# Graph attention layer: masked softmax sums, residual add, row normalisation

A Trainium2 kernel in raw Bass, and a series of changes to it. Each change is traced through the code, then its result is given.

The kernel handles 4096 nodes as 32 tiles of 128 rows, taken in quads of four, with `c` as a tile's place in its quad. For each tile the ACT writes the signs of the scores, and the DVE turns adjacency and signs into a minus and a plus mask with `cast`, `combine`, `turn` and `plus`. The PE sums the tables `btv` under these masks into PSUM banks `2 * c` and `2 * c + 1`, and the ACT's `evacuate` copies them into `post` with the row factors `ac`. The DVE's `moments` then joins the sums, divides by the denominator, adds the rows of `xn` and takes the statistics; the Pool engine computes the reciprocal deviation, the ACT normalises, and the last quad is finished by special code. Counting semaphores such as `cast_done`, `comb_done`, `sums_made` and `sums_out`, mostly one increment per tile, order the engines, and a flag read at run time chooses between this path and a general one.

## The inputs

The reference program's inputs, by name, type and shape:

~~~text
x: float32 [4096, 128]
adj: int32 [4096, 4096]
L0_gnn_W: float32 [128, 128]
L0_gnn_w1: float32 [1, 128]
L0_gnn_b1: float32 [1]
L0_gnn_w2: float32 [1, 128]
L0_gnn_b2: float32 [1]
~~~

## The kernel

This version passes the check below. Parts that the changes do not touch are left out, as marked.

~~~python
from contextlib import ExitStack
import concourse.bass as bass
from concourse import mybir
ALU = mybir.AluOpType
ACT = mybir.ActivationFunctionType
F32 = mybir.dt.float32
F16 = mybir.dt.float16
BF16 = mybir.dt.bfloat16
FP8 = mybir.dt.float8e5
I32 = mybir.dt.int32
U32 = mybir.dt.uint32
I8 = mybir.dt.int8
AX_X = mybir.AxisListType.X
P = 128
SQ = 32
NEG_SLOPE = 0.01
NEG_INF = 1.0e9
EPS = 1.0e-5
SCALE = 64.0
LOW = 2048.0
TINY = 2.0 ** -60
F2_SPAN = 13.8
F_ABS = 31.0
X_MAX = 510.0
X_MIN = 0.25
EDGE = -68.0
MINUS = 0x3C3C3C3C
PLUS = 0x80808080
def gat_kernel(nc, x, adj, W, w1, b1, w2, b2, out):
    N, D = x.shape
    NT = N // P
    QT = 4
    NQ = NT // QT
    A = P // SQ
    JA = N // A
    NK = JA // SQ
    KB = 4
    NB = NK // KB
    G = P // SQ
    DV = D + 1
    BCH = 4
    CN = NK // BCH
    NXB = NK // KB
    TB = G * JA
# ... lines 45 to 50 left out
    with ExitStack() as ctx:
        def sb(name, shape, dt):
            return ctx.enter_context(nc.sbuf_tensor(name, shape, dt))
        def sem(name):
            return ctx.enter_context(nc.semaphore(name))
# ... lines 56 to 107 left out
        xt1 = sb("xt1", [P, 1], F32)
        xeps = sb("xeps", [P, DV], F32)
        ntot = sb("ntot", [P, QT, DV], F32)
        rec = sb("rec", [P, QT], F32)
        bns = sb("bns", [P, 2, QT, 6], F32)
        mv = sb("mv", [P, 2, QT, 2], F32)
        vpe = sb("vpe", [P, QT], F32)
        mhalf = sb("mhalf", [P, QT], F32)
        rstd = sb("rstd", [P, 2, QT], F32)
        nmr = sb("nmr", [P, 2, QT], F32)
        own = sb("own", [P, 4, QT], F32)
        rec_l, vpe_l, rstd_l, nmr_l = (own[:, i] for i in range(4))
        gnmax = sb("gnmax", [P, 1], F32)
        gden = sb("gden", [P, 1], F32)
        ps = ctx.enter_context(nc.psum_tensor("ps", [P, 8, 512], F32))
        STAT_BANK = (3, 7)
        FIRST = 2
        ORDER = (1, 0, 2, 3)
        w_in = sem("w_in")
        w12_in = sem("w12_in")
        brow_in = sem("brow_in")
        b12_made = sem("b12_made")
        b12_ready = sem("b12_ready")
        f2l_act = sem("f2l_act")
        gram_made = sem("gram_made")
# ... lines 133 to 173 left out
        hi_ready = [sem(f"hi_ready{m}") for m in range(2)]
        table_ready = [sem(f"table_ready{m}") for m in range(2)]
        xt1_ready = sem("xt1_ready")
        xsum_made = sem("xsum_made")
        xeps_ready = sem("xeps_ready")
        sign_ready = sem("sign_ready")
        cast_done = sem("cast_done")
        comb_done = sem("comb_done")
        turn_done = sem("turn_done")
        plus_ready = sem("plus_ready")
        minus_made = sem("minus_made")
        sums_made = sem("sums_made")
        sums_out = sem("sums_out")
        sums_added = sem("sums_added")
        low_lifted = sem("low_lifted")
        total_ready = sem("total_ready")
        rec_ready = sem("rec_ready")
        y_done = sem("y_done")
        bn_step = sem("bn_step")
        mv_ready = sem("mv_ready")
        pool_step = sem("pool_step")
        rstd_ready = sem("rstd_ready")
        out_ready = sem("out_ready")
        last_step = sem("last_step")
        last_var_ready = sem("last_var_ready")
# ... lines 199 to 220 left out
        def xl_chunk(h):
            return xl.rearrange("p (n d) -> p n d", n=NK)[:, h * CN:(h + 1) * CN, :]
        EARLY = 4
        AHEAD = 3
        block = ctx.enter_context(nc.Block())
        def fast(eng):
            eng.wait_ge(flag_ready, 1)
            return eng.value_load(flag[0:1, 0:1], min_val=0, max_val=1)
        def apart(eng):
            eng.sem_inc(steps_begun[eng.engine], 1)
        def load_x(eng, a, h):
            bs = slice(h * NB // BCH, (h + 1) * NB // BCH)
            eng.dma_start(xl[a * SQ:(a + 1) * SQ, :].rearrange("r (b n) -> r b n", b=NB)[:, bs],
                          x_cols[a][:, bs]).then_inc(xl_in[h], 16)
        def load_part(eng, t, c, a):
            dst = nat[a * SQ:(a + 1) * SQ, c, :].rearrange("s (g c) -> s g c", g=G)
            eng.dma_start(dst, adj_v[t, a]).then_inc(nat_in[c], 16)
        def store_end(eng, g):
            eng.dma_start(out_t[NT - 1, g], post[g * SQ:(g + 1) * SQ, 1, 0, QT - 1, 0:D]).then_inc(end_stored, 16)
        @block.sync
        def _(sp):
            def load_near(t, c):
                for a in range(A // 2):
                    load_part(sp, t, c, a)
            def load_tile(q, c):
                sp.wait_ge(cast_done, QT * q + c - QT + 1)
                apart(sp)
                load_near(QT * q + c, c)
# ... lines 249 to 257 left out
            with sp.If(go):
                def load_quad(q, first=0):
                    for c in range(first, QT):
                        load_tile(q, c)
# ... lines 262 to 264 left out
                with sp.Fori(2, NQ // 2) as turn:
                    load_quad(2 * turn)
                    load_quad(2 * turn + 1)
                sp.wait_ge(out_ready, NQ - 1)
                for g in range(G):
                    sp.dma_start(out_u[NQ // 2 - 1, g][:, 0:QT], ybt[g * SQ:(g + 1) * SQ, 0]).then_inc(last_stored, 16)
# ... lines 271 to 318 left out
            def load_rows(h):
                for g in range(G):
                    pool.dma_start(xn[g * SQ:(g + 1) * SQ, h * NT // 2:(h + 1) * NT // 2, :],
                                   x_h[h, g]).then_inc(xn_in, 16)
# ... lines 323 to 351 left out
                def rows(q, s):
                    pool.wait_ge(mv_ready, q + 1)
                    apart(pool)
                    pool.tensor_scalar(nmr[:, s], mv[:, s, :, 0], -1.0, None, ALU.mult)
                    pool.tensor_scalar(vpe[:, :], mv[:, s, :, 1], EPS, None, ALU.add).then_inc(pool_step, 1)
                    pool.wait_ge(pool_step, 2 * q + 1)
                    pool.tensor_tensor(rstd[:, s], vpe[:, :], mhalf[:, :], ALU.pow).then_inc(pool_step, 1)
                    pool.wait_ge(pool_step, 2 * q + 2)
                    pool.tensor_tensor(nmr[:, s], nmr[:, s], rstd[:, s], ALU.mult).then_inc(rstd_ready, 1)
                def store(u):
                    pool.wait_ge(out_ready, 2 * u + 2)
                    for g in range(G):
                        pool.dma_start(out_u[u, g], ybt[g * SQ:(g + 1) * SQ].rearrange("p s c d -> p (s c) d")
                                       ).then_inc(out_stored, 16)
# ... lines 366 to 392 left out
        def _(act):
# ... lines 394 to 401 left out
            def load_far(t, c):
                for a in range(A // 2, A):
                    load_part(act, t, c, a)
            def signs(t, c, between={}):
                for g in range(G):
                    ins = act.activation(sgn[:, c, g * JA:(g + 1) * JA], f2b[:, :], ACT.Sign,
                                         bias=nf1l[:, bass.ds(G * t + g, 1)], scale=-1.0)
                    if g in between:
                        between[g]()
                ins.then_inc(sign_ready, 1)
            def xT_out(b):
                act.wait_ge(x_turned, b + 1)
                act.activation(xT[:, b * 512:(b + 1) * 512], ps[:, 4 + b % 2, :], ACT.Copy,
                               accum_out=xt8[:, b:b + 1]).then_inc(xT_ready, 1)
            def f2_copy():
                act.wait_ge(f1_made, 1)
                act.activation(f2l[:, 0:KB], ps[:, 0, FIRST * KB:FIRST * KB + KB], ACT.Copy).then_inc(f2l_act, 1)
            def f2_sums(i, n0):
                act.wait_ge(xv_ready, i + 1)
                for n in range(n0, n0 + KB):
                    at = ((i - 1) * KB + n - n0) * D
                    ins = act.activation(junk[:, at:at + D], xv[:, n * D:(n + 1) * D], ACT.Copy,
                                         accum_out=f2l[:, n:n + 1])
                ins.then_inc(f2l_act, 1)
            def scales(m, src):
                act.wait_ge(exp_ready, 2 - m)
                act.activation(cs[:, m, :], src[:, :], ACT.Copy, scale=SCALE * LOW).then_inc(cs_ready[m], 1)
                act.activation(btv[m][:, :, D], src[:, :], ACT.Copy, scale=SCALE).then_inc(den_hi[m], 1)
            def scale_act(h):
                act.wait_ge(cs_ready[0], 1)
                act.wait_ge(table_ready[1], h + 1)
                for i in range(CN):
                    ins = act.activation(ybuf[:, h, i], xl_chunk(h)[:, i], ACT.Copy,
                                         scale=cs[:, 0, h * CN + i:h * CN + i + 1])
                ins.then_inc(y_act, 1)
            def scale_first():
                act.wait_ge(cs_ready[1], 1)
                for i in range(KB):
                    n = (BCH - 1) * CN + i
                    ins = act.activation(ybuf[:, BCH - 1, i], xl_chunk(BCH - 1)[:, i], ACT.Copy, scale=cs[:, 1, n:n + 1])
                ins.then_inc(y1_act, 1)
            def rows_out():
                act.wait_ge(nf1_made, 2)
                for g in range(G):
                    rows = slice(g * SQ, (g + 1) * SQ)
                    act.activation(f1n[rows, :], ps[rows, 6, 128:256].rearrange("p (t g) -> p t g", g=G)[:, :, g],
                                   ACT.Copy, scale=-1.0).then_inc(f1n_ready, 1)
                act.activation(nf1l[:, FIRST * KB:], ps[:, 6, 128 + FIRST * KB:256], ACT.Copy).then_inc(nf1l_ready, 1)
                act.wait_ge(xsum_made, 1)
                act.activation(xeps[:, 0:D], ps[:, 0, 0:D], ACT.Copy, scale=LOW * TINY / N).then_inc(xeps_ready, 1)
            def split_x(m, h):
                if m == 1:
                    act.wait_ge(y_ready[1], h + 1)
                    if h == BCH - 1:
                        act.wait_ge(y1_act, 1)
                elif h == 0:
                    act.wait_ge(y_act, 1)
                else:
                    act.wait_ge(y_ready[0], h)
                act.activation(btv[m][:, h * CN:(h + 1) * CN, 0:D], ybuf[:, h], ACT.Copy,
                               scale=1.0 / LOW).then_inc(hi_ready[m], 1)
            xT_out(0)
            load_far(0, 0)
# ... lines 465 to 471 left out
            act.wait_ge(nf1_made, 1)
            act.activation(nf1l[:, 0:FIRST * KB], ps[:, 6, 384:384 + FIRST * KB], ACT.Copy).then_inc(nf1l_ready, 1)
            xT_out(2)
            load_far(2, 2)
            act.wait_ge(f2l_ready, 4)
            act.wait_ge(f2l_act, 3)
            act.activation(de[:, :], f2l[:, :], ACT.Exp, scale=NEG_SLOPE).then_inc(exp_ready, 1)
            scales(1, de)
# ... lines 480 to 487 left out
            split_x(1, 1)
            act.wait_ge(nF2_ready, 1)
            act.activation(be[:, :], f2l[:, :], ACT.Exp, bias=nF2[:, 0:1]).then_inc(exp_ready, 1)
            scales(0, be)
            xT_out(6)
            split_x(1, 2)
            act.wait_ge(cast_done, 1)
            load_far(QT, 0)
            xT_out(7)
            split_x(1, 3)
            signs(1, 1)
            rows_out()
            act.wait_ge(nf1l_ready, 2)
            signs(2, 2)
            act.wait_ge(cast_done, 2)
            load_far(QT + 1, 1)
            split_x(0, 1)
            scale_act(0)
            split_x(0, 0)
            act.wait_ge(cast_done, 3)
            load_far(QT + 2, 2)
            signs(3, 3, between={1: lambda: split_x(0, 2), 2: lambda: split_x(0, 3)})
            act.wait_ge(ea_ready, 1)
            act.activation(ac[:, :, :], ea[:, :, :], ACT.Exp).then_inc(rows_ready, 1)
            act.wait_ge(rows_ready, 1)
            act.activation(ac[:, 0, :], ac[:, 0, :], ACT.Copy, scale=0.5).then_inc(rows_ready, 1)
            go = fast(act)
            with act.If(go):
                def ahead(q, c, n, loaded=False):
                    t, slot = QT * q + c + n, (c + n) % QT
                    act.wait_ge(comb_done, t - QT + 1)
                    if not loaded:
                        load_far(t, slot)
                    signs(t, slot)
                def evacuate(q, s, c):
                    act.wait_ge(sums_made, QT * q + c + 1)
                    if c == 0 and not (isinstance(q, int) and q < 2):
                        act.wait_ge(total_ready, q - 1)
                    for m in range(2):
                        ins = act.activation(post[:, s, m, c, :], ps[:, 2 * c + m, 0:2 * DV], ACT.Copy,
                                             scale=ac[:, m, bass.ds(QT * q + c, 1)])
                    ins.then_inc(sums_out, 1)
                def normalise(q, s):
                    act.wait_ge(rstd_ready, q + 1)
                    for c in range(QT):
                        ins = act.activation(ybt[:, s, c, :], ybt[:, s, c, :], ACT.Identity,
                                             bias=nmr[:, s, c:c + 1], scale=rstd[:, s, c:c + 1])
                    ins.then_inc(out_ready, 1)
                LEAD = 6
                def quad(q, s, leads=(LEAD,) * QT):
                    for c in range(QT):
                        if c < len(leads):
                            ahead(q, c, leads[c])
                        evacuate(q, s, c)
                        if c == 3 and not (isinstance(q, int) and q < 1):
                            normalise(q - 1, 1 - s)
                act.wait_ge(rows_ready, 2)
                ahead(0, 0, 4, True)
                act.wait_ge(cast_done, QT)
                load_far(QT + 3, 3)
                evacuate(0, 0, 0)
                ahead(0, 1, 4, True)
                evacuate(0, 0, 1)
                ahead(0, 2, 4, True)
                evacuate(0, 0, 2)
                ahead(0, 3, 4, True)
                ahead(0, 3, 5)
                evacuate(0, 0, 3)
                ahead(0, 3, 6)
                quad(1, 1)
                with act.Fori(1, NQ // 2 - 1) as turn:
                    quad(2 * turn, 0)
                    quad(2 * turn + 1, 1)
                quad(NQ - 2, 0, (LEAD,) * 2)
                def evacuate_minus(c):
                    t = NT - QT + c
                    act.wait_ge(minus_made, t - EARLY + 1)
                    act.activation(post[:, 1, 1, c, :], ps[:, 2 * c + 1, 0:2 * DV], ACT.Copy,
                                   scale=ac[:, 1, t:t + 1]).then_inc(sums_out, 1)
                def normalise_last(i, c, w):
                    act.wait_ge(last_scale_step, 2 * (i + 1))
                    for k in range(c, c + w):
                        rows = post[:, 1, 0, k, 0:D]
                        ins = act.activation(rows, rows, ACT.Identity, bias=nmr_l[:, k:k + 1],
                                             scale=rstd_l[:, k:k + 1])
                    ins.then_inc(last_ready, 1)
# ... lines 574 to 591 left out
        def _(dve):
            def f2_products(i, n0, n1, s0=None, between=None):
                w = n1 - n0
                s0 = n0 if s0 is None else s0
                dve.wait_ge(xl_in[n0 // CN], 16 * A)
                dve.tensor_tensor(xv.rearrange("p (n d) -> p n d", n=NK)[:, n0:n1, :],
                                  xl.rearrange("p (n d) -> p n d", n=NK)[:, n0:n1, :],
                                  vsb[:, None, 0:D].to_broadcast([P, w, D]), ALU.mult).then_inc(xv_ready, 1)
                if between:
                    between()
                dve.wait_ge(xv_ready, i + 1)
                dve.tensor_reduce(f2l[:, s0:n1], xv.rearrange("p (n d) -> p n d", n=NK)[:, s0:n1, :], AX_X,
                                  ALU.add).then_inc(f2l_ready, 1)
            def f2_rows():
                dve.transpose(f2b.rearrange("p (b r k) -> p b k r", r=SQ, k=KB),
                              f2l.rearrange("p (b k o) -> p b k o", k=KB, o=1).to_broadcast([P, NB, KB, SQ])
                              ).then_inc(f2b_ready, 1)
            def spread_f1(part, n0, n1, bank, at):
                w = n1 - n0
                dve.wait_ge(f1_made, part + 1)
                dve.scalar_tensor_tensor(out=f1s[:, :, n0:n1],
                                         in0=ps[:, bank, None, at:at + w].to_broadcast([P, A, w]),
                                         scalar=b12[:, 0:1],
                                         in1=same.rearrange("p (a s) -> p a s", a=A)[:, :, 0:1].to_broadcast([P, A, w]),
                                         op0=ALU.add, op1=ALU.mult).then_inc(f1s_ready, 1)
            def stat_max(j, c0, c1):
                w = c1 - c0
                dve.wait_ge(stat_turned, j + 1)
                dve.tensor_reduce(stmax[0:w, j:j + 1], ps[0:w, STAT_BANK[j], P:2 * P], AX_X,
                                  ALU.max).then_inc(stmax_ready, 1)
                dve.wait_ge(stmax_ready, j + 1)
                dve.tensor_scalar(stdiag[0:w, c0:c1], ident[0:w, 0:w], stmax[0:w, j:j + 1], None,
                                  ALU.mult).then_inc(diag_ready, 1)
            def stat_out(j, c0, c1):
                dve.wait_ge(gst_made, j + 1)
                dve.tensor_copy(gst[:, c0:c1], ps[:, STAT_BANK[j], 64 + c0:64 + c1]).then_inc(gst_ready, 1)
                dve.wait_ge(gst_ready, j + 1)
            def scale_x(m, h, i0=0):
                w = CN - i0
                dve.tensor_tensor(ybuf[:, h, i0:], xl_chunk(h)[:, i0:],
                                  cs[:, m, h * CN + i0:(h + 1) * CN, None].to_broadcast([P, w, D]),
                                  ALU.mult).then_inc(y_ready[m], 1)
            def low_x(m, h):
                part = slice(h * CN, (h + 1) * CN)
                dve.wait_ge(hi_ready[m], h + 1 if m else ORDER.index(h) + 1)
                dve.scalar_tensor_tensor(out=btv[m][:, part, DV:DV + D], in0=btv[m][:, part, 0:D], scalar=-LOW,
                                         in1=ybuf[:, h], op0=ALU.mult, op1=ALU.add).then_inc(table_ready[m], 1)
            def cast(t, c, q):
                dve.wait_ge(nat_in[c], 16 * A * (q + 1))
                dve.tensor_scalar(mn[:, c % 2], nat[:, c], 0, EDGE, ALU.is_gt, ALU.mult).then_inc(cast_done, 1)
            def combine(t, c):
                dve.wait_ge(cast_done, t + 1)
                dve.wait_ge(sign_ready, t + 1)
                dve.scalar_tensor_tensor(out=mn_w[c % 2], in0=sgn_w[c], scalar=MINUS, in1=mn_w[c % 2],
                                         op0=ALU.bitwise_xor, op1=ALU.bitwise_and).then_inc(comb_done, 1)
            def turn(t, c):
                dve.wait_ge(comb_done, t + 1)
                if not (isinstance(t, int) and t < QT):
                    dve.wait_ge(sums_made, t - QT + 1)
                dve.transpose(turned[c].rearrange("p (b g s) -> p g b s", b=NB, g=G),
                              mn_w[c % 2].rearrange("p (g b r) -> p g b r", g=G, b=NB)).then_inc(turn_done, 1)
            def plus(t, c):
                dve.wait_ge(turn_done, t + 1)
                dve.tensor_scalar(plus_w[c], turned[c], PLUS, 1, ALU.bitwise_and,
                                  ALU.logical_shift_right).then_inc(plus_ready, 1)
            dve.wait_ge(consts_ready, 1)
            dve.tensor_reduce(pick[:, :], ident.rearrange("p (a r) -> p r a", a=A), AX_X,
                              ALU.add).then_inc(pick_ready, 1)
            dve.wait_ge(pick_ready, 1)
            dve.tensor_scalar(alike.rearrange("p (c s) -> p c s", c=A), pick[:, None, :].to_broadcast([P, A, SQ]),
                              -1.0, None, ALU.mult).then_inc(alike_ready, 1)
            dve.wait_ge(w12_made, 1)
            dve.tensor_copy(w12[:, :], ps[:, 7, 256:258]).then_inc(w12_ready, 1)
            dve.wait_ge(v_made, 1)
            dve.tensor_copy(vsb[:, :], ps[:, 6, 0:D + 2]).then_inc(vsb_ready, 1)
            dve.wait_ge(vsb_ready, 1)
            f2_products(0, KB, CN)
            f2_products(1, CN, 2 * CN, CN + KB)
            f2_products(2, 2 * CN, 3 * CN, 2 * CN + KB)
            dve.wait_ge(consts_ready, 2)
            dve.wait_ge(b12_ready, 1)
            def first_f1():
                dve.wait_ge(f2l_act, 2)
                spread_f1(0, 0, FIRST * KB, 0, 0)
            f2_products(3, 3 * CN, 4 * CN, between=first_f1)
            dve.wait_ge(f2l_ready, 4)
            dve.wait_ge(f2l_act, 3)
            f2_rows()
            dve.tensor_reduce(stat[:, 0:1], f2l[:, :], AX_X, ALU.max)
            dve.tensor_reduce(stat[:, 1:2], f2l[:, :], AX_X, ALU.min, negate=True).then_inc(stat_ready, 1)
            dve.wait_ge(cs_ready[1], 1)
            scale_x(1, 0)
            scale_x(1, 1)
            stat_max(0, 0, 2)
            scale_x(1, 2)
            scale_x(1, 3, KB)
            stat_out(0, 0, 2)
            dve.tensor_scalar(nF2[:, :], gst[:, 0:1], -1.0, None, ALU.mult).then_inc(nF2_ready, 1)
            cast(0, 0, 0)
            combine(0, 0)
            low_x(1, 0)
            turn(0, 0)
            low_x(1, 1)
            low_x(1, 2)
            low_x(1, 3)
            spread_f1(1, FIRST * KB, NK, 7, 0)
            dve.wait_ge(xT_ready, NB)
            dve.tensor_reduce(xt1[:, :], xt8[:, :], AX_X, ALU.add).then_inc(xt1_ready, 1)
            cast(1, 1, 0)
            combine(1, 1)
            dve.wait_ge(f1n_ready, G)
# ... lines 703 to 727 left out
            turn(3, 3)
            plus(3, 3)
            go = fast(dve)
            with dve.If(go):
                def pair(u, q, h):
                    for t, c in [(2 * u + i, 2 * h + i) for i in range(2)]:
                        cast(t, c, q)
                        combine(t, c)
                        turn(t, c)
                        plus(t, c)
                def moments(q, s):
                    if isinstance(q, int) and q == 0:
                        dve.wait_ge(xeps_ready, 1)
                    dve.wait_ge(xn_in, (16 * G if q < 4 else 32 * G) if isinstance(q, int) else 8 * G * (q - s))
                    dve.wait_ge(sums_out, QT * (q + 1))
                    dve.tensor_tensor(post[:, s, 0], post[:, s, 0], post[:, s, 1], ALU.add).then_inc(sums_added, 1)
                    dve.wait_ge(sums_added, q + 1)
                    dve.tensor_tensor(post[:, s, 1, :, 0:DV], post[:, s, 0, :, DV:2 * DV],
                                      xeps[:, None, :].to_broadcast([P, QT, DV]), ALU.add).then_inc(low_lifted, 1)
                    dve.wait_ge(low_lifted, q + 1)
                    dve.scalar_tensor_tensor(out=ntot[:, :, :], in0=post[:, s, 1, :, 0:DV], scalar=1.0 / LOW,
                                             in1=post[:, s, 0, :, 0:DV], op0=ALU.mult,
                                             op1=ALU.add).then_inc(total_ready, 1)
                    dve.wait_ge(total_ready, q + 1)
                    dve.reciprocal(rec[:, :], ntot[:, :, D]).then_inc(rec_ready, 1)
                    dve.wait_ge(rec_ready, q + 1)
                    if not (isinstance(q, int) and q < 2):
                        dve.wait_ge(out_stored, 8 * G * (q - s))
                    apart(dve)
                    for c in range(QT):
                        dve.scalar_tensor_tensor(out=ybt[:, s, c, :], in0=ntot[:, c, 0:D], scalar=rec[:, c:c + 1],
                                                 in1=xn[:, bass.ds(QT * q + c, 1), :].rearrange("p o d -> p (o d)"),
                                                 op0=ALU.mult, op1=ALU.add).then_inc(y_done, 1)
                    dve.wait_ge(y_done, QT * (q + 1))
                    for c in range(QT):
                        dve.bn_stats(bns[:, s, c, :], ybt[:, s, c, :]).then_inc(bn_step, 1)
                    dve.wait_ge(bn_step, QT * (q + 1))
                    apart(dve)
                    for c in range(QT):
                        ins = dve.bn_aggr(mv[:, s, c, :], bns[:, s, c, :])
                    ins.then_inc(mv_ready, 1)
                def quad(q, s):
                    pair(2 * q, q, 0)
                    moments(q - 2, s)
                    pair(2 * q + 1, q, 1)
                pair(2, 1, 0)
                pair(3, 1, 1)
                quad(2, 0)
                quad(3, 1)
                with dve.Fori(2, NQ // 2) as turn_q:
                    quad(2 * turn_q, 0)
                    quad(2 * turn_q + 1, 1)
                q, s = NQ - 1, 1
                steps = 0
                def step(ins):
                    nonlocal steps
                    steps += 1
                    ins.then_inc(last_step, 1)
                def finish(c, w):
                    total, rows = post[:, s, 1, c:c + w, DV:2 * DV], post[:, s, 0, c:c + w, 0:D]
                    step(dve.scalar_tensor_tensor(out=total, in0=low_part(c, w), scalar=1.0 / LOW,
                                                  in1=post[:, s, 0, c:c + w, 0:DV], op0=ALU.mult, op1=ALU.add))
                    dve.wait_ge(last_step, steps)
                    step(dve.reciprocal(rec_l[:, c:c + w], total[:, :, D]))
                    dve.wait_ge(last_step, steps)
                    for i in range(w):
                        step(dve.scalar_tensor_tensor(out=rows[:, i], in0=total[:, i, 0:D],
                                                      scalar=rec_l[:, c + i:c + i + 1], in1=xn[:, QT * q + c + i, :],
                                                      op0=ALU.mult, op1=ALU.add))
                    dve.wait_ge(last_step, steps)
                    for i in range(w):
                        step(dve.bn_stats(bns[:, s, c + i, :], rows[:, i]))
                    dve.wait_ge(last_step, steps)
                    for i in range(w):
                        step(dve.bn_aggr(mv[:, s, c + i, :], bns[:, s, c + i, :]))
                    dve.wait_ge(last_step, steps)
                    dve.tensor_scalar(vpe_l[:, c:c + w], mv[:, s, c:c + w, 1], EPS, None,
                                      ALU.add).then_inc(last_var_ready, 1)
                def low_part(c, w):
                    return post[:, s, 1, c:c + w, 0:DV] if c == 0 else post[:, s, 0, c:c + w, DV:2 * DV]
                def lift(c):
                    dve.wait_ge(sums_out, QT * q + c + 1)
                    low = post[:, s, 1, c, DV:2 * DV]
                    step(dve.tensor_tensor(low, low, xeps[:, :], ALU.add))
                def join(c):
                    t = QT * q + c
                    dve.wait_ge(sums_made, t + 1)
                    dve.wait_ge(last_step, steps)
                    step(dve.scalar_tensor_tensor(out=post[:, s, 0, c], in0=ps[:, 2 * c, 0:2 * DV],
                                                  scalar=ac[:, 0, t:t + 1], in1=post[:, s, 1, c], op0=ALU.mult,
                                                  op1=ALU.add))
                    dve.wait_ge(last_step, steps)
                moments(NQ - 2, 0)
                dve.wait_ge(xn_in, 32 * G)
                dve.wait_ge(rstd_ready, NQ - 2)
                dve.wait_ge(sums_out, QT * q + 2)
                step(dve.tensor_tensor(post[:, s, 0, 0:2], post[:, s, 0, 0:2], post[:, s, 1, 0:2], ALU.add))
                dve.wait_ge(last_step, steps)
                step(dve.tensor_tensor(post[:, s, 1, 0:2, 0:DV], post[:, s, 0, 0:2, DV:2 * DV],
                                       xeps[:, None, :].to_broadcast([P, 2, DV]), ALU.add))
                dve.wait_ge(last_step, steps)
                finish(0, 2)
                lift(2)
                join(2)
                finish(2, 1)
                lift(3)
                join(3)
                finish(3, 1)
                dve.wait_ge(last_rstd_ready, 3)
                rows = post[:, s, 0, QT - 1, 0:D]
                dve.tensor_scalar(rows, rows, mv[:, s, QT - 1, 0:1], rstd_l[:, QT - 1:QT], ALU.subtract,
                                  ALU.mult).then_inc(tile_ready, 1)
            with dve.Else():
                f2r = bt[:, 0].bitcast(F32)[:, 0:N]
                z = bt[:, 1].bitcast(F32)[:, 0:N]
                s_nat = sgn[:, :].rearrange("p t n -> p (t n)").bitcast(F32)
                pT = msk[:, 0:2].rearrange("p t m n -> p (t m n)").bitcast(F32)
                dve.wait_ge(sign_ready, EARLY)
                dve.wait_ge(sums_made, EARLY)
                for j in range(2 * A):
                    dve.wait_ge(g_f2_made, j + 1)
                    dve.tensor_copy(f2r[:, j * 512:(j + 1) * 512].rearrange("p (t g s) -> p t g s", g=G, s=SQ),
                                    ps[:, j % 2, :].rearrange("p (t s g) -> p t g s", g=G, s=SQ)).then_inc(g_f2_ready, 1)
                dve.wait_ge(g_f2_ready, 2 * A)
                dve.wait_ge(xn_in, 32 * G)
                STEPS = 7
                with dve.Fori(0, NT) as t:
                    dve.tensor_scalar(z, f2r, f1n[:, bass.ds(t, 1)], None, ALU.add).then_inc(g_step, 1)
                    dve.wait_ge(g_step, STEPS * t + 1)
                    dve.scalar_tensor_tensor(out=z, in0=z, scalar=NEG_SLOPE, in1=z, op0=ALU.mult,
# ... lines 858 to 863 left out
                    dve.scalar_tensor_tensor(out=s_nat, in0=s_nat, scalar=NEG_INF, in1=z, op0=ALU.mult,
                                             op1=ALU.add).then_inc(g_step, 1)
                    dve.wait_ge(g_step, STEPS * t + 4)
                    dve.tensor_reduce(gnmax[:, 0:1], s_nat, AX_X, ALU.max, negate=True).then_inc(g_max_ready, 1)
                    for j in range(NXB):
                        dve.wait_ge(g_turned, NXB * t + j + 1)
                        dve.tensor_copy(pT[:, j * 512:(j + 1) * 512], ps[:, j % 2, :]).then_inc(g_pt_ready, 1)
                    dve.reciprocal(rec[:, 0:1], gden[:, 0:1]).then_inc(g_step, 1)
                    dve.wait_ge(g_step, STEPS * t + 5)
                    dve.wait_ge(g_sum_made, t + 1)
                    dve.scalar_tensor_tensor(out=ybt[:, 0, 0, :], in0=ps[:, 2, 0:D], scalar=rec[:, 0:1],
                                             in1=xn[:, bass.ds(t, 1), :].rearrange("p o d -> p (o d)"),
                                             op0=ALU.mult, op1=ALU.add).then_inc(g_step, 1)
                    dve.wait_ge(g_step, STEPS * t + 6)
                    dve.bn_stats(bns[:, 0, 0, :], ybt[:, 0, 0, :]).then_inc(g_step, 1)
                    dve.wait_ge(g_step, STEPS * t + 7)
                    apart(dve)
                    dve.bn_aggr(mv[:, 0, 0, :], bns[:, 0, 0, :]).then_inc(mv_ready, 1)
                    dve.wait_ge(g_rstd, t + 1)
                    apart(dve)
                    dve.tensor_scalar(ybt[:, 1, 0, :], ybt[:, 0, 0, :], mv[:, 0, 0, 0:1], rstd[:, 0, 0:1],
                                      ALU.subtract, ALU.mult).then_inc(g_out_ready, 1)
            dve.nop()
        @block.tensor
        def _(pe):
            def turn_stats(j, c0, c1):
                pe.wait_ge(stat_ready, j + 1)
                pe.transpose(ps[0:c1 - c0, STAT_BANK[j], P:2 * P], stat[:, c0:c1],
                             ident[:, :]).then_inc(stat_turned, 1)
            def widen_stats(j, c0, c1):
                pe.wait_ge(diag_ready, j + 1)
                pe.matmul(ps[:, STAT_BANK[j], 64 + c0:64 + c1], ones[0:c1 - c0, :], stdiag[0:c1 - c0, c0:c1],
                          start=True, stop=True).then_inc(gst_made, 1)
            def turn_x(b):
                pe.wait_ge(xl_in[b // 2], 16 * A)
                if b >= 2:
                    pe.wait_ge(xT_ready, b - 1)
                for k in range(KB):
                    n = b * KB + k
                    ins = pe.transpose(ps[:, 4 + b % 2, k * P:(k + 1) * P], xl[:, n * D:(n + 1) * D], ident[:, :])
                ins.then_inc(x_turned, 1)
            def f1_columns(b):
                pe.wait_ge(xT_ready, b + 1)
                bank, n0 = (0, 0) if b < FIRST else (7, FIRST * KB)
                for k in range(KB):
                    n = b * KB + k
                    if b == 0:
                        to, v = ps[:, 0, n:n + FIRST * KB + 1:FIRST * KB], vsb[:, D:D + 2]
                    else:
                        to, v = ps[:, bank, n - n0:n - n0 + 1], vsb[:, D:D + 1]
                    ins = pe.matmul(to, xT[:, n * P:(n + 1) * P], v, start=True, stop=True)
                if b in (FIRST - 1, NB - 1):
                    ins.then_inc(f1_made, 1)
# ... lines 917 to 948 left out
            f1_columns(7)
            def edge_sums(c, m, n0=0, n1=NK, first=0, last=NK):
                for n in range(n0, n1):
                    ins = pe.matmul(ps[:, 2 * c + m, 0:2 * DV], mask_f[c][m][:, n // KB, n % KB, :], btv[m][:, n, :],
                                    start=(n == first), stop=(n == last - 1))
                return ins
            def minus_sums(t, h):
                pe.wait_ge(table_ready[1], h + 1)
                return edge_sums(t, 1, h * CN, (h + 1) * CN)
            def gram(h):
                pe.wait_ge(hi_ready[1], h + 1)
                for n in range(h * CN, (h + 1) * CN):
                    ins = pe.matmul(ps[:, 4, 0:D], btv[1][:, n, 0:D], btv[1][:, n, 0:D], start=(n == 0),
                                    stop=(n == NK - 1))
                return ins
            def plus_sums(h, tiles):
                pe.wait_ge(table_ready[0], ORDER.index(h) + 1)
                for t in tiles:
                    pe.wait_ge(plus_ready, t + 1)
                    ins = edge_sums(t, 0, h * CN, (h + 1) * CN, ORDER[0] * CN, (ORDER[-1] + 1) * CN)
                    if h == ORDER[-1]:
                        ins.then_inc(sums_made, 1)
            gram(0)
            gram(1)
            pe.wait_ge(f1s_ready, 2)
            pe.wait_ge(nf1l_ready, 1)
            pe.matmul(ps[:, 6, 128:256], alike[:, :], f1s.rearrange("p a n -> p (a n)"), start=True,
                      stop=True).then_inc(nf1_made, 1)
            gram(2)
            gram(3).then_inc(gram_made, 1)
            pe.wait_ge(xt1_ready, 1)
            pe.matmul(ps[:, 0, 0:D], xt1[:, 0:1].to_broadcast([P, P]), ident[:, :], start=True,
                      stop=True).then_inc(xsum_made, 1)
            pe.wait_ge(turn_done, 1)
            pe.wait_ge(den_ready[1], 1)
            minus_sums(0, 0)
# ... lines 985 to 989 left out
            pe.wait_ge(gst_ready, 1)
            pe.wait_ge(turn_done, 2)
            edge_sums(1, 1)
            pe.wait_ge(xT_ready, NB)
            pe.wait_ge(turn_done, 3)
            edge_sums(2, 1)
            pe.wait_ge(den_ready[0], 1)
# ... lines 997 to 1004 left out
            pe.wait_ge(nf1l_ready, 2)
            pe.wait_ge(turn_done, 4)
            edge_sums(3, 1)
            for h in ORDER:
                plus_sums(h, [3])
            go = fast(pe)
            with pe.If(go):
                def tile(t, c):
                    pe.wait_ge(sums_out, t - QT + 1)
                    pe.wait_ge(turn_done, t + 1)
                    apart(pe)
                    edge_sums(c, 1).then_inc(minus_made, 1)
                    pe.wait_ge(plus_ready, t + 1)
                    apart(pe)
                    edge_sums(c, 0).then_inc(sums_made, 1)
                with pe.Fori(1, NQ) as q:
                    for c in range(QT):
                        tile(QT * q + c, c)
            with pe.Else():
                P_nat = sgn[:, :].rearrange("p t n -> p (t n)").bitcast(F32)
                pT = msk[:, 0:2].rearrange("p t m n -> p (t m n)").bitcast(F32)
                for j in range(2 * A):
                    a, half = j // 2, j % 2
                    if j >= 2:
                        pe.wait_ge(g_f2_ready, j - 1)
                    pe.matmul(ps[:, j % 2, :], ident[:, a * SQ:a * SQ + 1].to_broadcast([P, P]),
                              f2b[:, half * 512:(half + 1) * 512], start=True, stop=True).then_inc(g_f2_made, 1)
                pe.wait_ge(g_f2_ready, 2 * A)
                pe.wait_ge(xn_in, 32 * G)
                with pe.Fori(0, NT) as t:
                    pe.wait_ge(g_exp_ready, t + 1)
# ... lines 1036 to 1048 left out
_INS = ["x", "adj", "L0_gnn_W", "L0_gnn_w1", "L0_gnn_b1", "L0_gnn_w2", "L0_gnn_b2"]
def kernel(**inputs):
# ... lines 1051 to 1055 left out
    for name in _INS:
        a = np.ascontiguousarray(inputs[name])
        arrays[f"in_{name}"] = a
        args.append(nc.dram_tensor(f"in_{name}", a.shape, mybir.dt.from_np(a.dtype), kind="ExternalInput").ap())
    out = nc.dram_tensor("out", inputs["x"].shape, F32, kind="ExternalOutput").ap()
# ... lines 1061 to 1064 left out
~~~

## The check

Each version is built for the chip and then run in the instruction-level simulator with its race detector on. The run must end, and the outputs must be finite and agree with the reference within bounds. A version can fail by a data race (a PSUM bank conflict among them), a semaphore race, a deadlock, NaN or inf, wrong values, a read of memory that it has not written, or a refusal by the build. The simulator fills memory that was never written with NaN and refuses most reads of bytes that still belong to an earlier tile.

## Change 1, to the kernel above

~~~diff
--- before.py
+++ after.py
@@ -117,6 +117,8 @@
         nmr = sb("nmr", [P, 2, QT], F32)
         own = sb("own", [P, 4, QT], F32)
         rec_l, vpe_l, rstd_l, nmr_l = (own[:, i] for i in range(4))
+        ac_low = sb("ac_low", [P, 1], F32)
+        ac_rec = sb("ac_rec", [P, 1], F32)
         gnmax = sb("gnmax", [P, 1], F32)
         gden = sb("gden", [P, 1], F32)
         ps = ctx.enter_context(nc.psum_tensor("ps", [P, 8, 512], F32))
@@ -183,6 +185,7 @@
         plus_ready = sem("plus_ready")
         minus_made = sem("minus_made")
         sums_made = sem("sums_made")
+        rest_made = sem("rest_made")
         sums_out = sem("sums_out")
         sums_added = sem("sums_added")
         low_lifted = sem("low_lifted")
@@ -783,6 +786,16 @@
                     nonlocal steps
                     steps += 1
                     ins.then_inc(last_step, 1)
+                def moments_last(c, w):
+                    rows = post[:, s, 0, c:c + w, 0:D]
+                    for i in range(w):
+                        step(dve.bn_stats(bns[:, s, c + i, :], rows[:, i]))
+                    dve.wait_ge(last_step, steps)
+                    for i in range(w):
+                        step(dve.bn_aggr(mv[:, s, c + i, :], bns[:, s, c + i, :]))
+                    dve.wait_ge(last_step, steps)
+                    dve.tensor_scalar(vpe_l[:, c:c + w], mv[:, s, c:c + w, 1], EPS, None,
+                                      ALU.add).then_inc(last_var_ready, 1)
                 def finish(c, w):
                     total, rows = post[:, s, 1, c:c + w, DV:2 * DV], post[:, s, 0, c:c + w, 0:D]
                     step(dve.scalar_tensor_tensor(out=total, in0=low_part(c, w), scalar=1.0 / LOW,
@@ -795,14 +808,7 @@
                                                       scalar=rec_l[:, c + i:c + i + 1], in1=xn[:, QT * q + c + i, :],
                                                       op0=ALU.mult, op1=ALU.add))
                     dve.wait_ge(last_step, steps)
-                    for i in range(w):
-                        step(dve.bn_stats(bns[:, s, c + i, :], rows[:, i]))
-                    dve.wait_ge(last_step, steps)
-                    for i in range(w):
-                        step(dve.bn_aggr(mv[:, s, c + i, :], bns[:, s, c + i, :]))
-                    dve.wait_ge(last_step, steps)
-                    dve.tensor_scalar(vpe_l[:, c:c + w], mv[:, s, c:c + w, 1], EPS, None,
-                                      ALU.add).then_inc(last_var_ready, 1)
+                    moments_last(c, w)
                 def low_part(c, w):
                     return post[:, s, 1, c:c + w, 0:DV] if c == 0 else post[:, s, 0, c:c + w, DV:2 * DV]
                 def lift(c):
@@ -830,11 +836,34 @@
                 lift(2)
                 join(2)
                 finish(2, 1)
-                lift(3)
-                join(3)
-                finish(3, 1)
+                c, t = QT - 1, NT - 1
+                rows, rest, den = post[:, s, 0, c, 0:D], post[:, s, 1, c, 0:DV], post[:, s, 1, c, D:DV]
+                step(dve.tensor_scalar(ac_low[:, :], ac[:, 0, t:t + 1], 1.0 / LOW, None, ALU.mult))
+                dve.wait_ge(sums_out, NT)
+                low = post[:, s, 1, c, DV:2 * DV]
+                step(dve.tensor_tensor(low, low, xeps[:, :], ALU.add))
+                dve.wait_ge(last_step, steps)
+                step(dve.scalar_tensor_tensor(out=rest, in0=low, scalar=1.0 / LOW, in1=rest, op0=ALU.mult, op1=ALU.add))
+                dve.wait_ge(last_step, steps)
+                dve.wait_ge(rest_made, 1)
+                step(dve.scalar_tensor_tensor(out=rest, in0=ps[:, 2 * c, DV:2 * DV], scalar=ac_low[:, :], in1=rest,
+                                              op0=ALU.mult, op1=ALU.add))
+                dve.wait_ge(last_step, steps)
+                step(dve.scalar_tensor_tensor(out=den, in0=ps[:, 2 * c, D:DV], scalar=ac[:, 0, t:t + 1], in1=den,
+                                              op0=ALU.mult, op1=ALU.add))
+                dve.wait_ge(last_step, steps)
+                step(dve.reciprocal(rec_l[:, c:c + 1], den))
+                dve.wait_ge(last_step, steps)
+                step(dve.tensor_scalar(ac_rec[:, :], ac[:, 0, t:t + 1], rec_l[:, c:c + 1], None, ALU.mult))
+                step(dve.scalar_tensor_tensor(out=rows, in0=rest[:, 0:D], scalar=rec_l[:, c:c + 1], in1=xn[:, t, :],
+                                              op0=ALU.mult, op1=ALU.add))
+                dve.wait_ge(last_step, steps)
+                dve.wait_ge(sums_made, NT)
+                step(dve.scalar_tensor_tensor(out=rows, in0=ps[:, 0, 0:D], scalar=ac_rec[:, :], in1=rows,
+                                              op0=ALU.mult, op1=ALU.add))
+                dve.wait_ge(last_step, steps)
+                moments_last(c, 1)
                 dve.wait_ge(last_rstd_ready, 3)
-                rows = post[:, s, 0, QT - 1, 0:D]
                 dve.tensor_scalar(rows, rows, mv[:, s, QT - 1, 0:1], rstd_l[:, QT - 1:QT], ALU.subtract,
                                   ALU.mult).then_inc(tile_ready, 1)
             with dve.Else():
@@ -1017,9 +1046,24 @@
                     pe.wait_ge(plus_ready, t + 1)
                     apart(pe)
                     edge_sums(c, 0).then_inc(sums_made, 1)
-                with pe.Fori(1, NQ) as q:
+                with pe.Fori(1, NQ - 1) as q:
                     for c in range(QT):
                         tile(QT * q + c, c)
+                for c in range(QT - 1):
+                    tile(NT - QT + c, c)
+                c, t = QT - 1, NT - 1
+                pe.wait_ge(turn_done, t + 1)
+                edge_sums(c, 1).then_inc(minus_made, 1)
+                pe.wait_ge(plus_ready, t + 1)
+                for n in range(NK):
+                    ins = pe.matmul(ps[:, 2 * c, D:2 * DV], mask_f[c][0][:, n // KB, n % KB, :], btv[0][:, n, D:2 * DV],
+                                    start=(n == 0), stop=(n == NK - 1))
+                ins.then_inc(rest_made, 1)
+                pe.wait_ge(sums_out, NT - QT + 1)
+                for n in range(NK):
+                    ins = pe.matmul(ps[:, 0, 0:D], mask_f[c][0][:, n // KB, n % KB, :], btv[0][:, n, 0:D],
+                                    start=(n == 0), stop=(n == NK - 1))
+                ins.then_inc(sums_made, 1)
             with pe.Else():
                 P_nat = sgn[:, :].rearrange("p t n -> p (t n)").bitcast(F32)
                 pT = msk[:, 0:2].rearrange("p t m n -> p (t m n)").bitcast(F32)
~~~

The last tile's plus sums are split: the PE puts columns `D:2 * DV` in `ps` bank 6, then columns `0:D` in bank 0, and the DVE finishes that tile through `rest`, `den` and `ac_rec`. Two things are to be checked: whether the last tile's matmuls write banks 6 and 7 only after tile `NT - 5` is evacuated, and whether bank 0 is evacuated before its columns `0:D` are rewritten.

`edge_sums(c, m)` writes bank `2 * c + m`, so the last tile, with `c` = 3, uses banks 7 and 6, as tile 27 did. The ACT's `evacuate` reads those banks and adds one to `sums_out` per tile; tile 27's count is 28. `tile(t, c)` opens with `pe.wait_ge(sums_out, t - QT + 1)`, which is 25, 26 and 27 for tiles 28 to 30. The peeled tile opens with `pe.wait_ge(turn_done, t + 1)`.

`turn_done` 32 leads back to the ACT through `combine`'s wait for `sign_ready` 32 and through `moments(5, 1)`, which waits for `sums_out` 24. The signs of tile 31 come from `ahead` at quad 6, `c` = 1, before tile 25 is evacuated. The PE thus knows only of tile 26's evacuation when `edge_sums(c, 1)` writes bank 7, and nothing orders that write behind tile 27's read of the bank.

Bank 0 belongs to tile 28, and `pe.wait_ge(sums_out, NT - QT + 1)`, 29, stands before its rewrite. That wait follows the writes to banks 7 and 6, so those stay in conflict with the ACT.

Verdict: it fails with a data race.

Result: the version failed with a data race.

~~~text
PsumBankConflict: PSUM bank conflict (core 0): PE WRITE(ps) and the earlier Activation READ(ps) both use PSUM bank 7, partitions 0-31, and nothing orders them: the earlier instruction is Activation instruction #332 and engine PE is only synchronized with Activation instructions through #330. Two engines may not access one 2048-byte PSUM bank within the same 32-partition quadrant at the same time, reads included and whether or not their bytes overlap (here partitions 0-127 on Activation and 0-127 on PE): the bank is one single-ported RAM per partition and the hardware does not arbitrate. On trn2 the NEFF runs to completion and NRT reports TRAINIUM_NC_ERROR_TYPE_PSUM_COLLISION (NRT_EXEC_COMPLETED_WITH_ERR, code 1004), a colliding read can return corrupted data and a colliding Activation or DVE write is mostly dropped; measured for every pairing of a PE write, an Activation read or write and a DVE read or write in one block, clean across quadrants and across banks. Order the two with a semaphore wait, or put them on different banks. (neuron-cc's scheduler fences such pairs, in a pass concourse does not run; Tile serializes the accesses to each PSUM bank.)
[cut]
~~~

## Change 2, to the kernel above

~~~diff
--- before.py
+++ after.py
@@ -497,10 +497,10 @@
             split_x(1, 3)
             signs(1, 1)
             rows_out()
+            act.wait_ge(cast_done, 2)
+            load_far(QT + 1, 1)
             act.wait_ge(nf1l_ready, 2)
             signs(2, 2)
-            act.wait_ge(cast_done, 2)
-            load_far(QT + 1, 1)
             split_x(0, 1)
             scale_act(0)
             split_x(0, 0)
@@ -543,14 +543,12 @@
                             normalise(q - 1, 1 - s)
                 act.wait_ge(rows_ready, 2)
                 ahead(0, 0, 4, True)
-                act.wait_ge(cast_done, QT)
-                load_far(QT + 3, 3)
                 evacuate(0, 0, 0)
                 ahead(0, 1, 4, True)
                 evacuate(0, 0, 1)
                 ahead(0, 2, 4, True)
                 evacuate(0, 0, 2)
-                ahead(0, 3, 4, True)
+                ahead(0, 3, 4)
                 ahead(0, 3, 5)
                 evacuate(0, 0, 3)
                 ahead(0, 3, 6)
~~~

On the ACT queue `load_far(QT + 1, 1)` moves ahead of `signs(2, 2)`, and the far load of tile `QT + 3` moves into `ahead(0, 3, 4)`. Two things are to be checked: whether `cast_done` can reach 2 without anything the ACT issues after that wait, and whether the `comb_done` wait in `ahead` ensures that `cast` has read `nat` slot 3 before the load overwrites it.

`rows_out()` still precedes the moved wait, and it contains `act.wait_ge(xsum_made, 1)`. The PE raises `xsum_made` behind `pe.wait_ge(xt1_ready, 1)`, and the DVE raises `xt1_ready` in the instruction directly before `cast(1, 1, 0)`. Only that cast's wait for `nat_in[1]` 64 remains. The wait has moved ahead of `act.wait_ge(nf1l_ready, 2)` and `signs(2, 2)` alone; neither raises `nat_in`, and the highest `sign_ready` count that the DVE needs before this cast is 1, in `combine(0, 0)`. So `cast_done` reaches 2 with the ACT standing there, and slot 1 has then been read.

`ahead(0, 3, 4)` gives `t` = 7 and slot 3, and waits for `comb_done` 4. `turn(3, 3)` waits for the same count and precedes `pair(2, 1, 0)`, so the four increments are those of tiles 0 to 3. `combine` for tile 3 waits for `cast_done` 4, the end of the cast that reads `nat[:, 3]`; `load_far(7, 3)` issues after that. Before it, in this branch, the ACT waits for `rows_ready` 2, which it raises itself, and for `sums_made` 1 to 3 and `comb_done` 1 to 4, from tiles 0 to 3, while `cast(7, 3, 1)` comes later, so no circle closes.

Verdict: it passes the check.

Result: the version passed the check.

## Change 3, to the kernel above

~~~diff
--- before.py
+++ after.py
@@ -670,10 +670,9 @@
             f2_products(2, 2 * CN, 3 * CN, 2 * CN + KB)
             dve.wait_ge(consts_ready, 2)
             dve.wait_ge(b12_ready, 1)
-            def first_f1():
-                dve.wait_ge(f2l_act, 2)
-                spread_f1(0, 0, FIRST * KB, 0, 0)
-            f2_products(3, 3 * CN, 4 * CN, between=first_f1)
+            dve.wait_ge(f2l_act, 2)
+            spread_f1(0, 0, FIRST * KB, 0, 0)
+            f2_products(3, 3 * CN, 4 * CN)
             dve.wait_ge(f2l_ready, 4)
             dve.wait_ge(f2l_act, 3)
             f2_rows()
@@ -681,12 +680,12 @@
             dve.tensor_reduce(stat[:, 1:2], f2l[:, :], AX_X, ALU.min, negate=True).then_inc(stat_ready, 1)
             dve.wait_ge(cs_ready[1], 1)
             scale_x(1, 0)
+            stat_max(0, 0, 2)
             scale_x(1, 1)
-            stat_max(0, 0, 2)
-            scale_x(1, 2)
-            scale_x(1, 3, KB)
             stat_out(0, 0, 2)
             dve.tensor_scalar(nF2[:, :], gst[:, 0:1], -1.0, None, ALU.mult).then_inc(nF2_ready, 1)
+            scale_x(1, 2)
+            scale_x(1, 3)
             cast(0, 0, 0)
             combine(0, 0)
             low_x(1, 0)
@@ -737,8 +736,8 @@
                         plus(t, c)
                 def moments(q, s):
                     if isinstance(q, int) and q == 0:
+                        dve.wait_ge(xn_in, 16 * G)
                         dve.wait_ge(xeps_ready, 1)
-                    dve.wait_ge(xn_in, (16 * G if q < 4 else 32 * G) if isinstance(q, int) else 8 * G * (q - s))
                     dve.wait_ge(sums_out, QT * (q + 1))
                     dve.tensor_tensor(post[:, s, 0], post[:, s, 0], post[:, s, 1], ALU.add).then_inc(sums_added, 1)
                     dve.wait_ge(sums_added, q + 1)
~~~

The DVE's `spread_f1`, `stat_max`, `stat_out` and `nF2` steps move earlier, `scale_x(1, 3)` loses its `KB` start, and `moments` waits on `xn_in` only at quad 0. Two things are to be checked: whether every element of `ybuf[:, BCH - 1]` has one writer or ordered writers across `scale_x` and `scale_first`, and whether every row of `xn` has landed before `moments` reads it.

`scale_x(1, 3)` now has `i0=0`, so the DVE writes `ybuf[:, 3, 0:8]`. On the ACT `scale_first` writes `ybuf[:, BCH - 1, i]` for `i` 0 to 3, half of the same eight blocks. Both start from `cs_ready[1]` 1. `scale_first` signals `y1_act`, whose one printed wait is in `split_x`, on the ACT. Between `cs_ready[1]` and its write the DVE waits for `stat_turned`, `stmax_ready`, `gst_made` and `gst_ready`, raised by the PE and the DVE from the statistics; nothing printed puts any of them behind `scale_first`. Blocks 0 to 3 have two unordered writers, a data race. Both store `xl` times `cs[:, 1]`, and `split_x(1, 3)` waits for both, so either order leaves the same products; the race detector's rule is broken all the same.

`load_rows(h)` adds 4 times 16 to `xn_in` for 16 tiles. The wait for 64 covers tiles 0 to 15, but `moments` of quads 4 to 6 reads tiles 16 to 27, and `dve.wait_ge(xn_in, 32 * G)` follows `moments(NQ - 2, 0)`. No printed wait on `xn_in` covers those rows before `moments` reads them. Those reads lie in later quads; `scale_x(1, 3)` runs in the prologue.

Verdict: it fails with a data race.

Result: the version failed with a data race.

~~~text
RaceCondition: Single-core race (core 0)
WRITE(post) without proper synchronization with prior op WRITE(post) which is Activation instruction #36, but this WRITE is only synchronized with Activation instructions through #35.
Prior Instruction I-657 : ACT Activation wait:S[cs_ready1]>=1 out=[dt.float32@post_set+3072:[[4128, 128], [1, 128]]] in=[dt.float32@msk_set+7168:[[8192, 128], [1, 128]], 0, dt.float32@cs_set+56:[[64, 128], [1, 1]], 0] func=ActivationFunctionType.Copy 
Current Instruction I-1466 : DVE TensorTensor out=[dt.float32@post_set+3072:[[4128, 128], [1, 1024]]] in=[dt.float32@msk_set+7168:[[8192, 128], [1, 1024]], dt.float32@cs_set+56:[[64, 128], [1, 8], [0, 128]]] op=AluOpType.mult  update:S[y_ready1]++1
~~~

## Change 4, to the kernel above

~~~diff
--- before.py
+++ after.py
@@ -117,6 +117,8 @@
         nmr = sb("nmr", [P, 2, QT], F32)
         own = sb("own", [P, 4, QT], F32)
         rec_l, vpe_l, rstd_l, nmr_l = (own[:, i] for i in range(4))
+        ac_low = sb("ac_low", [P, 1], F32)
+        ac_rec = sb("ac_rec", [P, 1], F32)
         gnmax = sb("gnmax", [P, 1], F32)
         gden = sb("gden", [P, 1], F32)
         ps = ctx.enter_context(nc.psum_tensor("ps", [P, 8, 512], F32))
@@ -183,6 +185,7 @@
         plus_ready = sem("plus_ready")
         minus_made = sem("minus_made")
         sums_made = sem("sums_made")
+        rest_made = sem("rest_made")
         sums_out = sem("sums_out")
         sums_added = sem("sums_added")
         low_lifted = sem("low_lifted")
@@ -783,6 +786,16 @@
                     nonlocal steps
                     steps += 1
                     ins.then_inc(last_step, 1)
+                def moments_last(c, w):
+                    rows = post[:, s, 0, c:c + w, 0:D]
+                    for i in range(w):
+                        step(dve.bn_stats(bns[:, s, c + i, :], rows[:, i]))
+                    dve.wait_ge(last_step, steps)
+                    for i in range(w):
+                        step(dve.bn_aggr(mv[:, s, c + i, :], bns[:, s, c + i, :]))
+                    dve.wait_ge(last_step, steps)
+                    dve.tensor_scalar(vpe_l[:, c:c + w], mv[:, s, c:c + w, 1], EPS, None,
+                                      ALU.add).then_inc(last_var_ready, 1)
                 def finish(c, w):
                     total, rows = post[:, s, 1, c:c + w, DV:2 * DV], post[:, s, 0, c:c + w, 0:D]
                     step(dve.scalar_tensor_tensor(out=total, in0=low_part(c, w), scalar=1.0 / LOW,
@@ -795,14 +808,7 @@
                                                       scalar=rec_l[:, c + i:c + i + 1], in1=xn[:, QT * q + c + i, :],
                                                       op0=ALU.mult, op1=ALU.add))
                     dve.wait_ge(last_step, steps)
-                    for i in range(w):
-                        step(dve.bn_stats(bns[:, s, c + i, :], rows[:, i]))
-                    dve.wait_ge(last_step, steps)
-                    for i in range(w):
-                        step(dve.bn_aggr(mv[:, s, c + i, :], bns[:, s, c + i, :]))
-                    dve.wait_ge(last_step, steps)
-                    dve.tensor_scalar(vpe_l[:, c:c + w], mv[:, s, c:c + w, 1], EPS, None,
-                                      ALU.add).then_inc(last_var_ready, 1)
+                    moments_last(c, w)
                 def low_part(c, w):
                     return post[:, s, 1, c:c + w, 0:DV] if c == 0 else post[:, s, 0, c:c + w, DV:2 * DV]
                 def lift(c):
@@ -1017,9 +1023,25 @@
                     pe.wait_ge(plus_ready, t + 1)
                     apart(pe)
                     edge_sums(c, 0).then_inc(sums_made, 1)
-                with pe.Fori(1, NQ) as q:
+                with pe.Fori(1, NQ - 1) as q:
                     for c in range(QT):
                         tile(QT * q + c, c)
+                for c in range(QT - 1):
+                    tile(NT - QT + c, c)
+                c, t = QT - 1, NT - 1
+                pe.wait_ge(sums_out, t - QT + 1)
+                pe.wait_ge(turn_done, t + 1)
+                edge_sums(c, 1).then_inc(minus_made, 1)
+                pe.wait_ge(plus_ready, t + 1)
+                for n in range(NK):
+                    ins = pe.matmul(ps[:, 2 * c, D:2 * DV], mask_f[c][0][:, n // KB, n % KB, :], btv[0][:, n, D:2 * DV],
+                                    start=(n == 0), stop=(n == NK - 1))
+                ins.then_inc(rest_made, 1)
+                pe.wait_ge(sums_out, NT - QT + 1)
+                for n in range(NK):
+                    ins = pe.matmul(ps[:, 0, 0:D], mask_f[c][0][:, n // KB, n % KB, :], btv[0][:, n, 0:D],
+                                    start=(n == 0), stop=(n == NK - 1))
+                ins.then_inc(sums_made, 1)
             with pe.Else():
                 P_nat = sgn[:, :].rearrange("p t n -> p (t n)").bitcast(F32)
                 pT = msk[:, 0:2].rearrange("p t m n -> p (t m n)").bitcast(F32)
~~~

The PE peels the last tile and sums its plus columns `D:2 * DV` into `ps` bank 6 and columns `0:D` into bank 0, while the DVE keeps `lift(3)`, `join(3)` and `finish(3, 1)`, with `moments_last` factored out. Two things are to be checked: whether bank 0 is evacuated before the PE rewrites it, and whether `join(3)` reads every column where the PE puts that tile's sums.

Tile 28 has `c` = 0, so its plus sums lie in bank 0, and its evacuation is count 29 of `sums_out`. The PE passes `pe.wait_ge(sums_out, NT - QT + 1)`, 29, before it writes `ps[:, 0, 0:D]`. The DVE's joins read banks 4 and 6, so bank 0 has no earlier reader left. The wait for 28 likewise puts banks 6 and 7 behind tile 27's evacuation.

`join(3)` waits for `sums_made` 32 and reads `in0=ps[:, 2 * c, 0:2 * DV]`, bank 6 columns 0 to 257. For tile 31 the PE wrote columns 128 to 257 there. Columns 0 to 127 were last written by tile 27's `edge_sums(c, 0)`; the Trainium skill's page "PSUM — Partial Sum Buffer" says that a group's first matmul clears bits, and that bytes it does not write keep their data.

So `join(3)` scales tile 27's numerators by tile 31's `ac`, and `finish(3, 1)` divides by tile 31's denominator. Nothing printed reads the new sums in bank 0. The reads are ordered and the bytes written, so the last tile's rows come out finite and wrong.

Verdict: it gives wrong values.

Result: the version gave wrong values.

~~~text
output 0 (4096, 128): relative error 8.769e-02 (under 2e-2 is asked for); farthest at (3973, 114): -3.295682191848755 for 0.6749317049980164
~~~
